# A change to a kernel

A Trainium2 kernel in raw Bass. Each change is traced through the code before it is run; then its result is given, and at the end why.

## The inputs

From the reference program:

~~~python
kernel_name = 'mk_seq_preln_d1_jaxref_r4_6e9f82'
~~~

The reference program's inputs, by name, type and shape:

~~~text
L0_attn_u: float32 [4, 2048, 256]
L0_attn_W_in: float32 [1024, 256]
L0_attn_b_in: float32 [1024]
L0_attn_W_x: float32 [48, 512]
L0_attn_b_x: float32 [48]
L0_attn_W_dt: float32 [512, 16]
L0_attn_b_dt: float32 [512]
L0_attn_A_log: float32 [512, 16]
L0_attn_D: float32 [512]
L0_attn_W_out: float32 [256, 512]
L0_attn_b_out: float32 [256]
L0_ffn_Wg: float32 [4, 256]
L0_ffn_bg: float32 [4]
L0_ffn_Wi: float32 [1024, 256]
L0_ffn_Wo: float32 [256, 1024]
L0_ffn_A: float32 [4, 4, 256]
L0_ffn_B: float32 [4, 1024, 4]
~~~

## The kernel

This version passes the check below. Parts that the changes do not touch are left out, as marked.

~~~python
from contextlib import ExitStack
import concourse.bass as bass
from concourse import mybir
F32 = mybir.dt.float32
F32R = mybir.dt.float32r
ALU = mybir.AluOpType
ACT = mybir.ActivationFunctionType
AX = mybir.AxisListType.X
P = 128
BATCH, SEQ, D = 4, 2048, 256
DI, NS, RANK = 512, 16, 16
FF, NE, LR = 1024, 4, 4
T = 512
NC = BATCH * SEQ // T
TT = T // P
KD = D // P
M = DI // P
J = P // 32
KG = NS // 4
STEPS = M * KG
UNITS = STEPS * J
NF = FF // P
# ... lines 23 to 303 left out
    rows = [[[x.strip() for x in part.split(",") if x.strip()] for part in row.split("|")] for row in table]
# ... lines 305 to 337 left out
        for j, part in enumerate(row):
# ... lines 339 to 347 left out
    letter = name[0]
    if letter == "F":
        engine, by = "dve" if c == NC and when == "post" else "act", name
    elif letter == "K":
        engine, by = "dve", name
    elif letter == "C":
        engine, by = "act", "C1"
    elif letter == "E":
        engine, by = "dve", "S" + name[1]
    elif letter == "H":
        engine, by = "dve", f"H{LAST_H}"
    else:
        engine, by = "act", {"J": "S"}.get(letter, letter) + name[1]
    for s, row in enumerate(tables(c)[engine]):
        for j, part in enumerate(row):
# ... lines 363 to 368 left out
        free, bank = [x - UNITS for x in free], {}
# ... lines 370 to 401 left out
def block_program(nc, u, w_in, b_in, w_x, b_x, w_dt, b_dt, a_log, d_skip, w_out, b_out, w_ga, b_g, w_i, w_o,
                  lora_b, ident_in, nsum_in, tri_in, out):
    with ExitStack() as ctx:
        def sb(name, shape, dt=F32):
            return ctx.enter_context(nc.sbuf_tensor(name, shape, dt))
        def sem(name):
            return ctx.enter_context(nc.semaphore(name))
# ... lines 409 to 418 left out
        ident = sb("ident", [P, P])
# ... lines 420 to 424 left out
        b_x_sb = sb("b_x_sb", [P, 1])
# ... lines 426 to 432 left out
        xin = sb("xin", [P, TT, D])
        xn_t = [sb(f"xn_t{i}", [P, KD, T]) for i in range(2)]
        x_t = [sb(f"x_t{i}", [P, M, T]) for i in range(2)]
        dbc = sb("dbc", [P, T])
        dt_st = sb("dt_st", [P, T], F32R)
        z_dt = sb("z_dt", [P, 2, T])
        e_dt = sb("e_dt", [P, 2, T])
# ... lines 440 to 443 left out
        b_rep = sb("b_rep", [P, KG, T])
        c_rep = sb("c_rep", [P, KG, T])
        dt_rep = [sb(f"dt_rep{i}", [P, J, T]) for i in range(2)]
        dx_rep = [sb(f"dx_rep{i}", [P, J, T]) for i in range(2)]
        hs = [sb(f"hs{i}", [P, J, T]) for i in range(4)]
# ... lines 449 to 459 left out
        st1 = sb("st1", [P, TT, 6])
        mv1 = sb("mv1", [P, TT, 2])
        rs1 = sb("rs1", [P, TT])
        nt1 = sb("nt1", [P, TT])
# ... lines 464 to 481 left out
        decay = ctx.enter_context(nc.psum_tensor("decay", [P, J, T], F32))
        y_ps = ctx.enter_context(nc.psum_tensor("y_ps", [P, T], F32))
        banks = [ctx.enter_context(nc.psum_tensor(f"bank{i}", [P, 512], F32)) for i in range(BANKS)]
        banks += [decay[:, j, :] for j in range(J)] + [y_ps]
        filled = [sem(f"filled{i}") for i in range(len(banks))]
        freed = [sem(f"freed{i}") for i in range(len(banks))]
        (w_first, w_later, zeroed, a_ready, raw_rounded, weights_split, xin_loaded, ln1_part, ln1_root, ln1_newton, xn_ready,
         dt_hi, exp_dt, log_dt, delta_ready, dx_ready, bc_stored, ln2_var, ln1_halved,
         ln2_halved) = (sem(n) for n in (
            "w_first", "w_later", "zeroed", "a_ready", "raw_rounded", "weights_split", "xin_loaded", "ln1_part", "ln1_root",
            "ln1_newton", "xn_ready", "dt_hi", "exp_dt", "log_dt", "delta_ready", "dx_ready",
            "bc_stored", "ln2_var", "ln1_halved", "ln2_halved"))
        rep_stored = [sem(f"rep_stored{m}") for m in range(M)]
        dt_loaded = [sem(f"dt_loaded{i}") for i in range(2)]
        dx_loaded = [sem(f"dx_loaded{i}") for i in range(2)]
        b_loaded = [sem(f"b_loaded{k}") for k in range(KG)]
        c_loaded = [sem(f"c_loaded{k}") for k in range(KG)]
        (decay_ready, input_ready, scan_done, state_kept, prod_vector, prod_pool, nsum_done, gated_ready,
         bound_z, exp_z, log_z, sig_ready) = (sem(n) for n in (
            "decay_ready", "input_ready", "scan_done", "state_kept", "prod_vector", "prod_pool", "nsum_done",
            "gated_ready", "bound_z", "exp_z", "log_z", "sig_ready"))
        (xr_loaded, ln2_part, ln2_root, ln2_newton, x2_ready, router, router_exp, r1_ready,
         z2_ready) = (sem(n) for n in (
            "xr_loaded", "ln2_part", "ln2_root", "ln2_newton", "x2_ready", "router", "router_exp",
            "r1_ready", "z2_ready"))
        sp_turn, dve_turn, last_sums = sem("sp_turn"), sem("dve_turn"), sem("last_sums")
        skip_ready, bound_ready = sem("skip_ready"), sem("bound_ready")
        mask_step, second_step, weight_step = sem("mask_step"), sem("second_step"), sem("weight_step")
        weights_ready = sem("weights_ready")
# ... lines 511 to 516 stand in the diff
            return len(V_PAIRS) * c + V_PAIRS.index((s, h)) + 1
        def pool_products(c, s):
            return len(POOL_STEPS) * c + POOL_STEPS.index(s) + 1
        out_stored = [sem(f"out_stored{t}") for t in range(TT)]
        block = ctx.enter_context(nc.Block())
        def at_least(eng, s, value):
            if not (isinstance(value, int) and value <= 0):
# ... lines 524 to 526 left out
        def is_last(q):
            return isinstance(q, int) and q == NC - 1
# ... lines 529 to 534 left out
        def wait_read(eng, c, when, letter, numbers, own=None):
            latest = {}
            for n in numbers:
                b, count = used(f"{letter}{n}", c, AHEAD[when])
                order = used(f"{letter}{n}", c if isinstance(c, int) else LOOP_FROM, AHEAD[when])[1]
# ... lines 540 to 556 left out
        def newton(eng, g, i, q):
            rs, nt, nw, root, steps, halved = ((rs1, nt1, nw1, ln1_root, ln1_newton, ln1_halved) if i == 1
# ... lines 559 to 561 left out
            g.tensor_tensor(nw[:, 1], nw[:, 0], nw[:, 3], ALU.mult).then_inc(steps, 1)
            eng.wait_ge(steps, NEWTON_STEPS * q + 1)
            g.tensor_tensor(nw[:, 2], nw[:, 1], consts[:, 1], ALU.add).then_inc(steps, 1)
            eng.wait_ge(steps, NEWTON_STEPS * q + 2)
            g.tensor_tensor(rs[:], rs[:], nw[:, 2], ALU.mult).then_inc(steps, 1)
            eng.wait_ge(steps, NEWTON_STEPS * q + 3)
            g.tensor_tensor(nt[:], nw[:, 4], rs[:], ALU.mult).then_inc(steps, 1)
        raw_lora = hs[2][:].rearrange("p a t -> p (a t)").rearrange("p (a t) -> p a t", a=2)
        raw_b_out = hs[3][:, 0, 0:D]
        first_loads = ((w_in_sb[:], w_in), (ident[:], ident_in), (b_in_sb[:], b_in), (high_z[:], b_in[:, M:2 * M]),
                       (w_x_sb[:], w_x), (b_x_sb[:], b_x), (hs[1][:, 0, :], w_dt), (b_dt_sb[:], b_dt),
# ... lines 573 to 575 left out
        def wait_first(eng):
            eng.wait_ge(w_first, 16 * len(first_loads))
        def wait_later(eng):
# ... lines 579 to 585 stand in the diff
                sp.dma_start(dst, src).then_inc(w_later, 16)
            def load_rep(c, m):
                for kind, dst, loaded in ((1, dx_rep, dx_loaded), (0, dt_rep, dt_loaded)):
                    for n in range(4):
                        sp.dma_start(dst[m % 2][32 * n:32 * n + 32, :, :],
                                     rep_dram[kind, m].rearrange("(j d) t -> d j t", j=J)).then_inc(loaded[m % 2], 16)
            def load_bc(which, k):
                dst, s = ((b_rep, b_loaded), (c_rep, c_loaded))[which]
                for n in range(4):
                    sp.dma_start(dst[32 * n:32 * n + 32, k, :],
                                 bc_dram[which, 4 * k + n:4 * k + n + 1, :].to_broadcast([32, T])).then_inc(s[k], 16)
            def waits(*needs):
                for s_, at in needs:
                    at_least(sp, s_, at)
                    if not isinstance(at, int):
                        sp.sem_inc(sp_turn, 1)
# ... lines 602 to 605 left out
                b, count = used(name, c, ahead)
                return freed[b], count
            def store_rep(c, pair):
                back = [(loaded[i], 128 * c - (64 if pair == 0 else 0)) for loaded in (dt_loaded, dx_loaded) for i in range(2)]
                waits(*back, (delta_ready, 2 * c + pair + 1), (dx_ready, 2 * c + pair + 1))
                for i in (1, 0) if isinstance(c, int) and c == 0 and pair == 0 else range(2):
                    for kind, src in ((1, z_dt), (0, e_dt)):
                        sp.dma_start(rep_dram[kind, 2 * pair + i], src[:, i, :]).then_inc(rep_stored[2 * pair + i], 16)
            def chunk_rows(dram, c):
                return dram[bass.ds(c, 1)]
            def store_out(t, when, job, c, par):
                dst = chunk_rows(out, chunk_of(c, when))
                waits(read_by(f"K{t}", c, AHEAD[when]), (out_stored[t], 16 * chunk_of(c, when)))
                sp.dma_start(dst[:, t * P:(t + 1) * P, :].rearrange("o p d -> p (o d)"),
                             x1[odd_of(par, when)][:, t, :]).then_inc(out_stored[t], 16)
            def body(c, par, parts):
                def past(m):
                    return (decay_ready, UNITS * c + KG * J * m), (input_ready, STEPS * c + KG * m)
# ... lines 624 to 627 left out
                for s in range(STEPS):
# ... lines 629 to 636 left out
                    if "pre" in parts and s == 2 and (not isinstance(c, int) or c + 2 < NC):
                        src = chunk_rows(u, c + 2)
                        waits(filled_by("A1", c, 1))
                        sp.dma_start(xin[:], src.rearrange("o (t p) d -> p (o t) d", p=P)).then_inc(xin_loaded, 16)
# ... lines 641 to 649 left out
                    if "main" in parts and s == 11:
                        src = chunk_rows(u, c)
# ... lines 652 to 658 left out
                    if "main" in parts and "pre" in parts and s >= 12:
                        if s == 12:
                            waits((bc_stored, 32 * (c + 2)))
                        waits((input_ready, STEPS * c + s + 1))
# ... lines 663 to 673 left out
            sweep(sp, body)
            for t in range(TT):
                sp.wait_ge(out_stored[t], 16 * NC)
        @block.tensor
        def _(pe):
            def warm(turns):
                for _ in range(turns):
# ... lines 681 to 695 stand in the diff
            def wait_scans(b):
                if b < BANKS + J:
                    h = (b - BANKS) // 2
# ... lines 699 to 702 left out
            def job_pe(letter, i, when, job, c, par):
                q, odd = chunk_of(c, when), odd_of(par, when)
                if letter == "C" and i == 1:
                    if isinstance(c, int) and c < 0:
                        pe.wait_ge(weights_split, 1)
                    pe.wait_ge(dt_hi, q + 1)
                    pe.matmul(banks[used("C0", c, AHEAD[when])[0]][:], neg_id[:], dt_st[:], start=False, stop=True,
                              skip_group_check=True).then_inc(dt_rest, 1)
                    return
                if letter == "S":
                    t, half = divmod(i, 2)
                    pe.wait_ge(r1_ready, NP * q + i + 1)
                    pe.matmul(banks[used(f"J{i}", c, AHEAD[when])[0]][:], low_t[64:128, t * P:(t + 1) * P],
# ... lines 716 to 718 left out
                early = {"Y": "F", "Z": "J"}.get(letter)
# ... lines 720 to 729 left out
                if letter in "AG":
                    pe.wait_ge(xn_ready if letter == "A" else x2_ready, TT * (q + 1))
                    src = xin if letter == "A" else xr
                    for t in range(TT):
                        mm = pe.transpose(ps[:, t * P:(t + 1) * P], src[:, t, i * P:(i + 1) * P], ident[:])
                elif letter in "BE":
# ... lines 736 to 738 left out
                    for k in range(KD):
                        mm = pe.matmul(ps[:], w_in_sb[:, k, col:col + P], xn_t[odd][:, k, :], start=k == 0, stop=k == KD - 1)
                elif letter == "C":
                    for k in range(M):
                        needs("B", k)
                        mm = pe.matmul(ps[:], w_x_sb[:, k, :], x_t[odd][:, k, :], start=k == 0, stop=k == M - 1)
                elif letter == "D":
                    needs("C", 0)
                    mm = pe.matmul(ps[:], w_dt_st[:, i * P:(i + 1) * P], dt_st[:], start=True, stop=True)
# ... lines 748 to 752 left out
                elif letter in "YF":
# ... lines 754 to 764 left out
                    mm = pe.matmul(ps[:, cols], ones[:], b_out_st[:], start=False, stop=True, skip_group_check=is_last(q))
                elif letter == "H":
                    w = NE + NE * LR
                    needs("G", 0, 1)
                    for t in range(TT):
                        for k in range(KD):
                            mm = pe.matmul(ps[:, t * w:(t + 1) * w], x2_t[odd][:, k, t * P:(t + 1) * P], w_ga_sb[:, k, :],
                                           start=k == 0, stop=k == KD - 1)
                elif letter == "I":
                    needs("H", 0)
                    for t in range(TT):
                        mm = pe.transpose(ps[:, t * P:(t + 1) * P], pk[:, t].rearrange("p a b c d -> p (a b c d)"), ident[:])
                elif letter in "ZJ":
# ... lines 778 to 789 left out
                    mm = pe.matmul(ps[:], low_t[0:64, t * P:(t + 1) * P], lora_st[0:64, cols], start=False, stop=True,
                                   skip_group_check=is_last(q))
                elif letter == "T":
                    if is_last(q):
                        pe.wait_ge(last_sums, i + 1)
                        for f in range(4):
                            mm = pe.transpose(ps[:, f * P:(f + 1) * P], r1[i % 2][:, f * P:(f + 1) * P], ident[:])
                    else:
                        wait_read(pe, c, when, "J", [i], own=b)
                        for f in range(4):
                            for r in (r1, r2):
                                mm = pe.matmul(ps[:, f * P:(f + 1) * P], r[i % 2][:, f * P:(f + 1) * P], ident[:],
                                               start=r is r1, stop=r is r2, is_transpose=True)
                elif letter == "K":
                    needs("T", 2 * i, 2 * i + 1)
                    for f in range(NF):
                        mm = pe.matmul(ps[:, 0:D], r_t[:, f, :], w_o_sb[:, f, :], start=f == 0, stop=f == NF - 1)
# ... lines 807 to 812 stand in the diff
                    pe.wait_ge(prod_vector, vector_products(c, s, 0))
                    pe.wait_ge(prod_pool, pool_products(c, s))
                else:
                    pe.wait_ge(prod_vector, vector_products(c, s, 1))
                for j in range(J):
                    mm = pe.matmul(y_ps[32 * j:32 * j + 32, :], nsum[:], hs[s % 4][:, j, :], start=k == 0,
                                   stop=k == KG - 1, skip_group_check=True)
                mm.then_inc(nsum_done, 1)
                if k == 1:
                    pe.matmul(y_ps[:], skip[:, m, :], x_t[odd][:, m, :], start=False, stop=False, skip_group_check=True)
            def body(c, par, parts):
                if isinstance(c, int) and c == 0:
# ... lines 825 to 838 left out
        def _(act):
            nc.scalar.preload_act_table_set("natural_log_exp_and_others")
            act.wait_ge(zeroed, 1)
            def rates():
                nc.scalar.activation(a_sb[:], a_sb[:], ACT.Exp).then_inc(a_ready, 1)
                act.wait_ge(a_ready, 1)
                nc.scalar.mul(a_sb[:], a_sb[:], -1.0).then_inc(a_ready, 1)
                act.wait_ge(a_ready, 2)
            def first_block():
                wait_read(act, -1, "pre", "D", (0,))
# ... lines 849 to 858 stand in the diff
                    at_least(act, filled[b], count)
            def job_act(letter, i, when, job, c, par):
                q, odd = chunk_of(c, when), odd_of(par, when)
                big = not isinstance(q, int)
                if letter == "A":
                    if i == 0 and isinstance(c, int) and c < 0:
                        wait_first(act)
# ... lines 866 to 871 stand in the diff
                    nc.scalar.activation(x_t[odd][:, i, :], ps[:], ACT.Identity, bias=b_in_sb[:, i:i + 1]).then_inc(free, 1)
                elif letter == "F":
                    at_least(act, out_stored[i], 16 * (q - 1))
                    ps, free = wait_filled(act, job[:2], c, when)
                    nc.scalar.activation(x1[odd][:, i, :], ps[:, 0:D], ACT.Identity, accum_out=sum2[:, i:i + 1]).then_inc(free, 1)
                elif letter == "P":
# ... lines 878 to 880 left out
                    else:
                        if i == 1:
                            act.wait_ge(ln2_mean, q + 1)
                        for t in (2 * i - 2, 2 * i - 1):
                            last = nc.scalar.activation(xr[:, t, :], x1[odd][:, t, :], ACT.Square, bias=nw2[:, 4, t:t + 1],
                                                        accum_out=sq2[:, t:t + 1])
                        last.then_inc(ln2_var, 1)
                elif letter == "C" and i == 1:
                    act.wait_ge(dt_rest, q + 1)
                    b, _ = used("C0", c, AHEAD[when])
                    nc.scalar.activation(dt_st[64:128], banks[b][64:128], ACT.Identity,
                                         bias=b_x_sb[64:128, 0:1]).then_inc(freed[b], 1)
# ... lines 893 to 904 stand in the diff
                    if isinstance(q, int) and q == 0 and i == 0:
                        first_block()
                elif letter == "L":
                    wait_read(act, c, when, "D", (2 * i, 2 * i + 1))
                    both = slice(1 if isinstance(q, int) and q == 0 and i == 0 else 0, 2)
                    nc.scalar.activation(e_dt[:, both, :], e_dt[:, both, :], ACT.Exp, scale=-1.0).then_inc(exp_dt, 1)
                elif letter == "M":
# ... lines 912 to 920 stand in the diff
                    if i == 0:
                        at_least(act, gated_ready, M * q)
# ... lines 923 to 925 left out
                    nc.scalar.activation(e_gate[:], ps[:], ACT.Relu, bias=high_z[:, i:i + 1]).then_inc(bound_z, 1)
                elif letter == "V":
                    act.wait_ge(bound_z, M * q + i + 1)
                    nc.scalar.activation(e_gate[:], e_gate[:], ACT.Exp, scale=-1.0, bias=bound[:, 0:1]).then_inc(exp_z, 1)
                elif letter == "W":
                    act.wait_ge(exp_z, M * q + i + 1)
                    nc.scalar.activation(e_gate[:], e_gate[:], ACT.Ln, bias=1.0).then_inc(log_z, 1)
# ... lines 933 to 935 left out
                elif letter == "R":
                    mv, rs, nw, root, halved = (mv1, rs1, nw1, ln1_root, ln1_halved) if i == 1 else (mv2, rs2, nw2, ln2_root, ln2_halved)
                    var, over = mv[:, :, 1], 1.0
                    if i == 1:
                        act.wait_ge(ln1_part, 2 * (q + 1))
# ... lines 941 to 947 left out
                    nc.scalar.activation(nw[:, 3], var, ACT.Identity, scale=-0.5 * over, bias=consts[:, 2, 0:1]).then_inc(halved, 1)
                    nc.scalar.activation(rs[:], var, ACT.Ln, scale=over, bias=consts[:, 0, 0:1]).then_inc(root, 1)
# ... lines 950 to 952 left out
                    nc.scalar.activation(nw[:, 0], rs[:], ACT.Square).then_inc(root, 1)
                elif letter in "OQ":
# ... lines 955 to 960 stand in the diff
                    ps, free = wait_filled(act, job[:2], c, when)
                    nc.scalar.copy(x2_t[odd][:, i, :], ps[:]).then_inc(free, 1)
# ... lines 963 to 965 left out
                elif letter == "I":
                    at_least(act, z2_ready, NP * q)
                    ps, free = wait_filled(act, job[:2], c, when)
                    nc.scalar.activation(low_t[:], ps[:], ACT.Identity).then_inc(free, 1)
                elif letter == "J":
# ... lines 971 to 975 left out
                elif letter == "S":
                    act.wait_ge(z2_ready, NP * q + i + 1)
                    b, _ = used(f"J{i}", c, AHEAD[when])
                    nc.scalar.activation(r2[i % 2][:], banks[b][:], ACT.Relu,
                                         scale=wgt[odd][:, 1, i // 2:i // 2 + 1]).then_inc(freed[b], 1)
                elif letter == "T":
                    wait_moved(f"K{(i // 2 - 1) % TT}", i, job, c, when)
                    ps, free = wait_filled(act, job[:2], c, when)
                    nc.scalar.copy(r_t[:, 4 * (i % 2):4 * (i % 2) + 4, :].rearrange("p f t -> p (f t)"), ps[:]).then_inc(free, 1)
            def body(c, par, parts):
                for s in range(STEPS):
                    m, k = divmod(s, KG)
                    for j in range(J):
                        if j in (0, 2) and s >= 1 and "main" in parts:
                            keep_state(c, par % BATCH, s - 1, j // 2)
# ... lines 991 to 1006 stand in the diff
                    act.wait_ge(scan_done, UNITS * c + J * (s + 1))
                    last = hs[s % 4][:, js, T - 1]
                else:
                    act.wait_ge(prod_vector, vector_products(c, s, h))
                    last = decay[:, js, T - 1]
                nc.scalar.copy(state[:, b, J * s + 2 * h:J * s + 2 * h + 2], last).then_inc(state_kept, 1)
            sweep(act, body)
        @block.vector
        def _(dve):
# ... lines 1016 to 1020 left out
            def split_weights(st, raw, done):
                v.tensor_copy(st[:], raw).then_inc(raw_rounded, 1)
                dve.wait_ge(raw_rounded, done)
                for lo in (32, 96):
                    last = v.tensor_tensor(st[lo:lo + 32], raw[lo:lo + 32], st[lo:lo + 32].bitcast(F32), ALU.subtract)
                last.then_inc(weights_split, 1)
            def spread_skip():
                v.tensor_scalar(high_z[:], high_z[:], BOUND, None, ALU.add).then_inc(bound_ready, 1)
                for m in range(M):
                    last = v.tensor_scalar(skip[:, m, :], ident[:], d_sb[:, m:m + 1], None, ALU.mult)
                last.then_inc(skip_ready, 1)
            def split_lora(st, raw, done):
                for choice in range(2):
                    half = slice(64 * choice, 64 * choice + 64)
                    last = v.tensor_copy(st[half], raw[half, choice])
                last.then_inc(raw_rounded, 1)
                dve.wait_ge(raw_rounded, done)
                for choice in range(2):
                    rest = slice(64 * choice + 32, 64 * choice + 64)
                    last = v.tensor_tensor(st[rest], raw[rest, choice], st[rest].bitcast(F32), ALU.subtract)
                last.then_inc(weights_split, 1)
# ... lines 1042 to 1047 stand in the diff
                    dve.sem_inc(dve_turn, 1)
                    for t in range(TT):
                        last = v.bn_aggr(mv[:, t, :], st[:, t, :])
                last.then_inc(part, 1)
# ... lines 1052 to 1059 stand in the diff
                        wait_read(dve, c, when, "F", range(TT))
                    stats(i, x1[odd], st2, mv2, ln2_part, 0)
                elif letter == "S":
# ... lines 1063 to 1065 left out
                    v.scalar_tensor_tensor(out=silu[:], in0=banks[b][:], scalar=b_in_sb[:, M + i:M + i + 1], in1=e_gate[:],
                                           op0=ALU.add, op1=ALU.mult).then_inc(freed[b], 1)
                elif letter == "Y":
                    wait_read(dve, c, when, "E", (i,))
                    dve.wait_ge(nsum_done, STEPS * q + KG * (i + 1))
                    v.tensor_tensor(gated[odd][:, i, :], y_ps[:], silu[:], ALU.mult).then_inc(gated_ready, 1)
                elif letter == "F":
# ... lines 1073 to 1077 left out
                    v.tensor_tensor(x1[odd][:, i, :], ps[:, cols], xr[:, i, :], ALU.add).then_inc(free, 1)
                elif letter == "K":
                    ps, free = wait_filled(dve, job[:2], c, when)
                    v.tensor_tensor(x1[odd][:, i, :], ps[:, 0:D], x1[odd][:, i, :], ALU.add).then_inc(free, 1)
# ... lines 1082 to 1084 left out
                    weigh_choices(i, q, odd)
                elif letter == "R":
                    wait_read(dve, c, when, "J", (i,))
# ... lines 1088 to 1093 stand in the diff
                z = ps[:, 0:TT * w].rearrange("p (t w) -> p t w", t=TT)
                low = z[:, :, NE:].rearrange("p t (e r) -> p t e r", e=NE)
                lgp = ps[:, 80:96].rearrange("p (t e) -> p t e", t=TT)
# ... lines 1097 to 1101 left out
                if i == 0:
                    dve.wait_ge(filled[b], count)
                    v.tensor_tensor(lg[:], z[:, :, 0:NE], b_g_sb[:], ALU.add)
                    last = v.tensor_tensor(lgp, z[:, :, 0:NE], b_g_sb[:], ALU.add)
                else:
                    dve.wait_ge(mask_step, LAST_H * q + i)
                if i == 1:
                    v.tensor_reduce(mx[:], lg[:], AX, ALU.max)
                    v.tensor_tensor(gtp, lgp.unsqueeze(2).to_broadcast([P, TT, NE, NE]),
                                    lg[:].unsqueeze(3).to_broadcast([P, TT, NE, NE]), ALU.is_gt)
                    last = v.tensor_tensor(eqp, lgp.unsqueeze(2).to_broadcast([P, TT, NE, NE]),
                                           lg[:].unsqueeze(3).to_broadcast([P, TT, NE, NE]), ALU.is_equal)
                elif i == 2:
                    v.tensor_tensor(lm[:, :, 0:NE], lgp, mx[:].unsqueeze(2).to_broadcast([P, TT, NE]), ALU.subtract)
                    last = v.tensor_tensor(eq[:], eqp, tri[:], ALU.mult)
                elif i == 3:
                    last = v.tensor_tensor(gt[:], gtp, eq[:], ALU.add)
                elif i == 4:
                    last = v.tensor_reduce(rank, gt[:], AX, ALU.add)
                elif i == 5:
                    for a in range(2):
                        last = v.tensor_scalar(sel[:, a], rank, float(a), None, ALU.is_equal)
                elif i == 6:
# ... lines 1125 to 1127 left out
                    last = v.tensor_tensor(msk[:, :, 0], low, sel[:, 0].unsqueeze(3).to_broadcast([P, TT, NE, LR]), ALU.mult)
                elif i == 7:
                    v.tensor_reduce(second, own2[:], AX, ALU.add)
                    last = v.tensor_tensor(msk[:, :, 1], low, change[:].unsqueeze(3).to_broadcast([P, TT, NE, LR]), ALU.mult)
                elif i >= 8:
# ... lines 1133 to 1135 left out
                    if i == 8:
                        v.tensor_tensor(lm[:, :, NE], second, mx[:], ALU.subtract).then_inc(router, 1)
                        last = v.tensor_copy(parts_[:, :, :, 0].bitcast(F32R), flat.unsqueeze(2).to_broadcast(both))
                    else:
                        last = v.tensor_tensor(parts_[:, :, :, 1], flat.unsqueeze(2).to_broadcast(both), parts_[:, :, :, 0],
                                               ALU.subtract)
                last.then_inc(freed[b] if i == LAST_H else mask_step, 1)
            def weigh_choices(i, q, odd):
                if i == 0:
                    dve.wait_ge(router_exp, q + 1)
                    v.tensor_reduce(sm[:], pexp[:, :, 0:NE], AX, ALU.add).then_inc(weight_step, 1)
# ... lines 1147 to 1149 left out
            def times_c(c, s, h):
# ... lines 1151 to 1153 left out
                dve.wait_ge(scan_done, UNITS * c + J * s + 2 * h + 2)
                if s < KG and h == 0:
                    dve.wait_ge(c_loaded[k], 64 * (c + 1))
                v.tensor_tensor(hs[s % 4][:, js, :], decay[:, js, :], c_rep[:, k, :].unsqueeze(1).to_broadcast([P, 2, T]),
# ... lines 1158 to 1165 stand in the diff
                kept = j >= 2 and s in POOL_STEPS
                n = J * s + j
# ... lines 1168 to 1186 stand in the diff
                        wait_first(dve)
                        v.tensor_scalar(neg_id[:], ident[:], -1.0, None, ALU.mult)
                        split_weights(w_dt_st, hs[1][:, 0, :], 1)
                        spread_skip()
                        wait_later(dve)
                        v.tensor_scalar(ones[:], ident[:], 0.0, 1.0, ALU.mult, ALU.add)
                        split_weights(b_out_st, raw_b_out, 2)
                        split_lora(lora_st, raw_lora, 3)
                    for j in range(J):
# ... lines 1196 to 1200 left out
                                times_c(c, s, 0)
                        if j == 0 and s == 0 and "post" in parts:
                            times_c(c - 1, STEPS - 1, 1)
# ... lines 1204 to 1209 stand in the diff
        def _(pool):
            def job_pool(letter, i, when, job, c, par):
                q, odd = chunk_of(c, when), odd_of(par, when)
                g = nc.gpsimd
                if letter == "U":
                    pool.wait_ge(delta_ready, 2 * q + i + 1)
                    g.tensor_tensor(z_dt[:], e_dt[:], x_t[odd][:, 2 * i:2 * i + 2, :], ALU.mult).then_inc(dx_ready, 1)
                elif letter == "O":
                    newton(pool, g, i, q)
                elif letter == "W":
                    pool.wait_ge(second_step, q + 1)
                    g.tensor_tensor(wgt[odd][:, 1], pexp[:, :, NE], wgt[odd][:, 0], ALU.mult).then_inc(weights_ready, 1)
                elif letter == "V":
                    pool.wait_ge(log_dt, 2 * q + i + 1)
# ... lines 1224 to 1233 stand in the diff
            def times_c(c, s):
                if s not in POOL_STEPS:
                    return
                k = s % KG
                pool.wait_ge(scan_done, UNITS * c + J * (s + 1))
# ... lines 1239 to 1241 left out
                nc.gpsimd.tensor_tensor(hs[s % 4][:, 2:4, :], hs[s % 4][:, 2:4, :],
                                        c_rep[:, k, :].unsqueeze(1).to_broadcast([P, 2, T]), ALU.mult).then_inc(prod_pool, 1)
            def body(c, par, parts):
                for s in range(STEPS):
# ... lines 1246 to 1252 left out
                    if s == 0 and "post" in parts:
                        times_c(c - 1, STEPS - 1)
                    for job in side("pool", c, s, 0, parts):
# ... lines 1256 to 1262 stand in the diff
    import numpy as _np
    import concourse.bacc as _bacc
    from concourse import mybir as _mybir
# ... lines 1266 to 1286 left out
    a_log = x["L0_attn_A_log"].reshape(M, J, 32, KG, 4).transpose(4, 2, 0, 3, 1).reshape(P, UNITS)
# ... lines 1288 to 1304 left out
~~~

## The check

Each version is built for the chip and then run in the instruction-level simulator with its race detector on. The run must end, and the outputs must be finite and agree with the reference within bounds. A version can fail by a data race, a semaphore race, a deadlock, NaN or inf, wrong values, a read of memory that it has not written, or a refusal by the build. The simulator fills memory that was never written with NaN and refuses most reads of bytes that still belong to an earlier tile.

## Change 1, to the kernel above

~~~diff
--- before.py
+++ after.py
@@ -511,6 +511,7 @@
         ln2_mean, dt_rest = sem("ln2_mean"), sem("dt_rest")
         first_exp, first_log, first_delta, first_dx, first_filled, first_input = (sem(n) for n in (
             "first_exp", "first_log", "first_delta", "first_dx", "first_filled", "first_input"))
+        xin_first, first_spread, first_kept = sem("xin_first"), sem("first_spread"), sem("first_kept")
         WARM = 14
         NEWTON_STEPS = 4
         def vector_products(c, s, h):
@@ -579,7 +580,9 @@
             eng.wait_ge(w_later, 16 * len(later_loads))
         @block.sync
         def _(sp):
-            sp.dma_start(xin[:], u[0].rearrange("(t p) d -> p t d", p=P)).then_inc(xin_loaded, 16)
+            rows = u[0].rearrange("(t p) d -> p t d", p=P)
+            sp.dma_start(xin[:, 0:2, :], rows[:, 0:2, :]).then_inc(xin_first, 16)
+            sp.dma_start(xin[:, 2:4, :], rows[:, 2:4, :]).then_inc(xin_loaded, 16)
             for dst, src in first_loads:
                 sp.dma_start(dst, src).then_inc(w_first, 16)
             for dst, src in later_loads:
@@ -681,15 +684,20 @@
                     pe.matmul(y_ps[:, 0:256], state[:].rearrange("p b n -> p (b n)")[:, 0:P],
                               state[:].rearrange("p b n -> p (b n)"), start=True, stop=True)
             def spread_first():
-                for kind, ready, src in ((0, first_delta, e_dt), (1, first_dx, z_dt)):
-                    pe.wait_ge(ready, 1)
-                    for j in range(J):
-                        if kind == 1:
-                            pe.wait_ge(dt_loaded[0], 16 * (j + 1))
-                        for n in range(4):
-                            mm = pe.matmul(decay[32 * n:32 * n + 32, j, :], ident[:, 32 * j:32 * j + 32], src[:, 0, :],
-                                           start=True, stop=True)
-                        mm.then_inc(first_filled, 1)
+                def spread(dst, src, j):
+                    for n in range(4):
+                        mm = pe.matmul(dst[32 * n:32 * n + 32, :], ident[:, 32 * j:32 * j + 32], src[:, 0, :],
+                                       start=True, stop=True)
+                    return mm
+                pe.wait_ge(first_delta, 1)
+                for j in range(J):
+                    spread(decay[:, j, :], e_dt, j).then_inc(first_filled, 1)
+                    if j == 0:
+                        pe.wait_ge(first_dx, 1)
+                    else:
+                        pe.wait_ge(first_input, j)
+                        pe.wait_ge(dx_loaded[0], 16 * j)
+                    spread(y_ps[:], z_dt, j).then_inc(first_spread, 1)
             pe.wait_ge(zeroed, 1)
             warm(WARM)
             wait_first(pe)
@@ -807,6 +815,8 @@
                 mm.then_inc(filled[b], 1)
             def sum_states(c, s, odd):
                 m, k = divmod(s, KG)
+                if isinstance(c, int) and c == 0 and s == 0:
+                    pe.wait_ge(dx_loaded[0], 64)
                 if k == 0:
                     at_least(pe, gated_ready, M * c + m)
                 if s in POOL_STEPS:
@@ -849,10 +859,13 @@
                 nc.scalar.activation(e_dt[:, 0, :], e_dt[:, 0, :], ACT.Exp, scale=-1.0).then_inc(first_exp, 1)
                 act.wait_ge(first_exp, 1)
                 nc.scalar.activation(e_dt[:, 0, :], e_dt[:, 0, :], ACT.Ln, bias=1.0).then_inc(first_log, 1)
-            def keep_first():
-                for j in range(J):
-                    act.wait_ge(first_filled, j + 1)
-                    nc.scalar.copy(dt_rep[0][:, j, :], decay[:, j, :]).then_inc(dt_loaded[0], 16)
+            def keep_first(j):
+                act.wait_ge(first_filled, j + 1)
+                nc.scalar.copy(dt_rep[0][:, j, :], decay[:, j, :]).then_inc(first_kept, 1)
+                act.wait_ge(first_kept, j + 1)
+            def keep_dx(j):
+                act.wait_ge(first_spread, j + 1)
+                nc.scalar.copy(dx_rep[0][:, j, :], y_ps[:]).then_inc(dx_loaded[0], 16)
             def wait_moved(name, i, job, c, when):
                 b, count = used(name, c, AHEAD[when] - (i < 2))
                 if b != used(job[:2], c, AHEAD[when])[0]:
@@ -866,6 +879,8 @@
                     ps, free = wait_filled(act, job[:2], c, when)
                     nc.scalar.copy(xn_t[odd][:, i, :], ps[:]).then_inc(free, 1)
                 elif letter == "B":
+                    if i == 0 and isinstance(c, int) and c < 0:
+                        rates()
                     at_least(act, gated_ready, M * (q - 2) + i + 1 if big or q >= 2 else 0)
                     at_least(act, dx_ready, 2 * (q - 1) if big or q >= 2 else 0)
                     ps, free = wait_filled(act, job[:2], c, when)
@@ -893,12 +908,12 @@
                 elif letter == "C":
                     at_least(act, bc_stored, 32 * q)
                     ps, _ = wait_filled(act, job[:2], c, when)
+                    nc.scalar.activation(dt_st[:], ps[:], ACT.Identity, bias=b_x_sb[:, 0:1]).then_inc(dt_hi, 1)
                     nc.scalar.activation(dbc[:], ps[:], ACT.Identity, bias=b_x_sb[:, 0:1])
-                    nc.scalar.activation(dt_st[:], ps[:], ACT.Identity, bias=b_x_sb[:, 0:1]).then_inc(dt_hi, 1)
                 elif letter == "D":
                     at_least(act, rep_stored[(i + 2) % M], 32 * (q + i // 2))
                     if isinstance(q, int) and q == 0 and i == 2:
-                        act.wait_ge(first_filled, 2 * J)
+                        act.wait_ge(first_spread, J)
                     ps, free = wait_filled(act, job[:2], c, when)
                     nc.scalar.activation(z_dt[:, i % 2, :], ps[:], ACT.Relu, bias=b_dt_sb[:, i:i + 1])
                     nc.scalar.activation(e_dt[:, i % 2, :], ps[:], ACT.Abs, bias=b_dt_sb[:, i:i + 1]).then_inc(free, 1)
@@ -912,9 +927,6 @@
                     act.wait_ge(exp_dt, 2 * q + i + 1)
                     both = slice(1 if isinstance(q, int) and q == 0 and i == 0 else 0, 2)
                     nc.scalar.activation(e_dt[:, both, :], e_dt[:, both, :], ACT.Ln, bias=1.0).then_inc(log_dt, 1)
-                    if isinstance(q, int) and q == 0 and i == 0:
-                        keep_first()
-                        rates()
                 elif letter == "E":
                     if i == 0:
                         act.wait_ge(bound_ready, 1)
@@ -955,6 +967,8 @@
                     src, dst, rs, nt, newton, done = ((xin, xin, rs1, nt1, ln1_newton, xn_ready) if letter == "O"
                                                       else (x1[odd], xr, rs2, nt2, ln2_newton, x2_ready))
                     act.wait_ge(newton, NEWTON_STEPS * (q + 1))
+                    if letter == "O" and i >= 2 and isinstance(q, int) and q == 0:
+                        return
                     nc.scalar.activation(dst[:, i, :], src[:, i, :], ACT.Identity, scale=rs[:, i:i + 1],
                                          bias=nt[:, i:i + 1]).then_inc(done, 1)
                 elif letter == "G":
@@ -991,16 +1005,21 @@
                         if j in (0, 2) and s == 0 and "post" in parts:
                             keep_state(c - 1, (par - 1) % BATCH, STEPS - 1, j // 2)
                         if "main" in parts:
-                            if j == 0 and k == 0:
+                            first = isinstance(c, int) and c == 0 and s == 0
+                            if j == 0 and k == 0 and not first:
                                 act.wait_ge(dt_loaded[m % 2], 128 * c + 64 * (m // 2 + 1))
-                            if isinstance(c, int) and c == 0 and s == 0:
-                                act.wait_ge(dx_loaded[0], 16 * (j + 1))
+                            if first:
+                                keep_first(j)
                             if j in (0, 2):
                                 at_least(act, state_kept, 2 * (STEPS * c + s) - 1 + j // 2)
                             nc.scalar.activation(decay[:, j, :], dt_rep[m % 2][:, j, :], ACT.Exp,
                                                  scale=a_sb[:, J * s + j:J * s + j + 1]).then_inc(decay_ready, 1)
+                            if first:
+                                keep_dx(j)
                         for job in side("act", c, s, j, parts):
                             job_act(*job, c, par)
+                if isinstance(c, int) and c < 0:
+                    act.sem_inc(dt_loaded[0], 64)
             def keep_state(c, b, s, h):
                 js = slice(2 * h, 2 * h + 2)
                 if h == 1 and s in POOL_STEPS:
@@ -1042,6 +1061,8 @@
             def stats(i, src, st, mv, part, turn):
                 if i == 0:
                     for t in range(TT):
+                        if part is ln1_part and isinstance(turn, int) and turn == 0 and t == 2:
+                            dve.wait_ge(xin_loaded, 16)
                         last = v.bn_stats(st[:, t, :], src[:, t, :])
                 else:
                     dve.wait_ge(part, 2 * turn + 1)
@@ -1052,8 +1073,13 @@
             def job_dve(letter, i, when, job, c, par):
                 q, odd = chunk_of(c, when), odd_of(par, when)
                 if letter == "N":
+                    if isinstance(q, int) and q == 1:
+                        return
                     if i == 0:
-                        dve.wait_ge(xin_loaded, 16 * (q + 1))
+                        if isinstance(q, int) and q == 0:
+                            dve.wait_ge(xin_first, 16)
+                        else:
+                            dve.wait_ge(xin_loaded, 16 * (q + 1))
                     stats(i, xin, st1, mv1, ln1_part, q)
                 elif letter == "P":
                     if i == 0:
@@ -1088,6 +1114,11 @@
                     v.tensor_tensor(r1[i % 2][:], r1[i % 2][:], r2[i % 2][:], ALU.add).then_inc(last_sums, 1)
                 elif letter == "O":
                     newton(dve, v, i, q)
+                    if i == 1:
+                        dve.wait_ge(ln1_newton, NEWTON_STEPS)
+                        for t in (2, 3):
+                            v.tensor_scalar(xin[:, t, :], xin[:, t, :], rs1[:, t:t + 1], nt1[:, t:t + 1], ALU.mult,
+                                            ALU.add).then_inc(xn_ready, 1)
             def route(i, c, when, q):
                 b, count = used("H0", c, AHEAD[when])
                 ps, w = banks[b], NE + NE * LR
@@ -1158,8 +1189,7 @@
                                 ALU.mult).then_inc(prod_vector, 1)
             def scan(c, b, s, j):
                 if isinstance(c, int) and c == 0 and s == 0:
-                    if j in (0, 2):
-                        dve.wait_ge(first_input, 1 + j // 2)
+                    first_product(j)
                 elif j == 0:
                     dve.wait_ge(input_ready, STEPS * c + s + 1)
                 dve.wait_ge(decay_ready, UNITS * c + J * s + j + 1)
@@ -1168,19 +1198,17 @@
                 v.tensor_tensor_scan(hs[s % 4][:, j, :] if kept else decay[:, j, :], decay[:, j, :], hs[s % 4][:, j, :],
                                      state[:, b, n:n + 1], ALU.mult, ALU.add).then_inc(scan_done, 1)
             def first_step():
-                for m, log, delta, dx in ((0, first_log, first_delta, first_dx), (1, log_dt, delta_ready, dx_ready)):
-                    dve.wait_ge(log, 1)
-                    v.tensor_tensor(e_dt[:, m, :], e_dt[:, m, :], z_dt[:, m, :], ALU.add).then_inc(delta, 1)
-                    dve.wait_ge(delta, 1)
-                    v.tensor_tensor(z_dt[:, m, :], e_dt[:, m, :], x_t[0][:, m, :], ALU.mult).then_inc(dx, 1)
-                dve.wait_ge(b_loaded[0], 64)
-                for h in range(2):
-                    for j in (2 * h, 2 * h + 1):
-                        dve.wait_ge(first_filled, J + j + 1)
-                        v.tensor_copy(dx_rep[0][:, j, :], decay[:, j, :]).then_inc(dx_loaded[0], 16)
-                    dve.wait_ge(dx_loaded[0], 32 * (h + 1))
-                    v.tensor_tensor(hs[0][:, 2 * h:2 * h + 2, :], dx_rep[0][:, 2 * h:2 * h + 2, :],
-                                    b_rep[:, 0, :].unsqueeze(1).to_broadcast([P, 2, T]), ALU.mult).then_inc(first_input, 1)
+                dve.wait_ge(first_log, 1)
+                v.tensor_tensor(e_dt[:, 0, :], e_dt[:, 0, :], z_dt[:, 0, :], ALU.add).then_inc(first_delta, 1)
+                dve.wait_ge(first_delta, 1)
+                v.tensor_tensor(z_dt[:, 0, :], e_dt[:, 0, :], x_t[0][:, 0, :], ALU.mult).then_inc(first_dx, 1)
+            def first_product(j):
+                if j == 0:
+                    dve.wait_ge(b_loaded[0], 64)
+                dve.wait_ge(first_spread, j + 1)
+                last = v.tensor_tensor(hs[0][:, j, :], y_ps[:], b_rep[:, 0, :], ALU.mult)
+                last.then_inc(first_input, 1)
+                dve.wait_ge(first_input, j + 1)
             def body(c, par, parts):
                 for s in range(STEPS):
                     if "main" not in parts and "pre" in parts and s == 2:
@@ -1204,6 +1232,9 @@
                         for job in side("dve", c, s, j, parts):
                             job_dve(*job, c, par)
                 if "main" not in parts and "pre" in parts:
+                    dve.wait_ge(xin_loaded, 32)
+                    stats(0, xin, st1, mv1, ln1_part, 1)
+                    stats(1, xin, st1, mv1, ln1_part, 1)
                     first_step()
             sweep(dve, body)
         @block.gpsimd
@@ -1224,10 +1255,17 @@
                     g.tensor_tensor(e_dt[:], e_dt[:], z_dt[:], ALU.add).then_inc(delta_ready, 1)
             def times_b(c, par, s):
                 m, k = divmod(s, KG)
-                if k == 0 or (isinstance(c, int) and c == 0 and s == 1):
+                first = isinstance(c, int) and c == 0 and s == 1
+                if k == 0:
                     pool.wait_ge(dx_loaded[m % 2], 128 * c + 64 * (m // 2 + 1))
                 if m == 0:
                     pool.wait_ge(b_loaded[k], 64 * (c + 1))
+                if first:
+                    for j in range(J):
+                        pool.wait_ge(dx_loaded[0], 16 * (j + 1))
+                        last = nc.gpsimd.tensor_tensor(hs[1][:, j, :], dx_rep[0][:, j, :], b_rep[:, 1, :], ALU.mult)
+                    last.then_inc(input_ready, 1)
+                    return
                 at_least(pool, nsum_done, STEPS * c + s - 3)
                 nc.gpsimd.tensor_tensor(hs[s % 4][:], dx_rep[m % 2][:], b_rep[:, k, :].unsqueeze(1).to_broadcast([P, J, T]),
                                         ALU.mult).then_inc(input_ready, 1)
@@ -1256,7 +1294,10 @@
                         job_pool(*job, c, par)
                 if "main" not in parts and "pre" in parts:
                     pool.wait_ge(weights_split, 3)
-                    pool.wait_ge(first_input, 2)
+                    pool.wait_ge(log_dt, 1)
+                    nc.gpsimd.tensor_tensor(e_dt[:, 1, :], e_dt[:, 1, :], z_dt[:, 1, :], ALU.add).then_inc(delta_ready, 1)
+                    pool.wait_ge(delta_ready, 1)
+                    nc.gpsimd.tensor_tensor(z_dt[:, 1, :], e_dt[:, 1, :], x_t[0][:, 1, :], ALU.mult).then_inc(dx_ready, 1)
                     pool.sem_inc(input_ready, 1)
             sweep(pool, body)
 def kernel(**inputs):
~~~

### Trace

1. The hunks, in order.
 - New semaphores xin_first, first_spread and first_kept.
 - SP splits the chunk 0 load of xin: rows 0:2 increment xin_first, rows 2:4 increment xin_loaded.
 - spread_first sends dt to the decay banks and dx to the single bank y_ps, four turns.
 - sum_states at c=0, s=0 waits dx_loaded[0] >= 64.
 - ACT keep_first becomes per-j, and keep_dx is added, reading y_ps.
 - ACT B0 at c<0 runs rates(), which leaves job M.
 - ACT C swaps the dt_st and dbc activations.
 - ACT D2 waits first_spread J instead of first_filled 2J.
 - ACT O skips t=2,3 for q=0, and DVE O1 does them.
 - ACT body interleaves keep_first and keep_dx, and adds 64 to dt_loaded[0] at c<0.
 - DVE stats and N handle xin halves and chunk 1 at the end of the prelude.
 - DVE scan uses first_product(j), reading y_ps. first_step keeps only m=0.
 - Pool times_b gets a first case for s=1, and its prelude does m=1.

2. Load split. xin_loaded is 16 after the second half and 32 after the chunk 1 load. DVE for q=0 waits xin_first 16, and at t=2 `dve.wait_ge(xin_loaded, 16)`. The prelude tail waits xin_loaded 32. SP's chunk 1 load follows `waits(filled_by("A1", c, 1))`, so the transposes of chunk 0 have read xin. The counts hold.

3. Statistics for q=1. ln1_part takes 2 from chunk 0, then stats(0,..,1) makes 3, stats(1,..,1) waits 2*1+1 = 3 and makes 4. ACT R waits 2*(1+1) = 4. Is mv1 still being read for q=0 when it is overwritten? The DVE's O1 waits its Newton steps earlier on the same queue, and those follow ACT's R, but the opening waits of newton are left out.

4. xn_ready. For q=0 ACT gives two increments (t=0,1) and DVE two (t=2,3), and PE waits TT*1 = 4, so all four are needed. The DVE operands are SBUF fp32 with [P,1] scalars, which is legal. Whether DVE gets O1 for any other chunk lies in the left-out tables. If it does not, only chunk 0 is affected.

5. First-step dt. PE spreads j=0 into decay[:,0,:] and first_filled = 1. ACT keep_first(0) waits 1, copies to dt_rep[0], increments first_kept and waits 1, then Exp writes decay[:,0,:]. The read and the write of that bank are on ACT with the wait between. PE's later writes go to other decay banks. At j=3 first_filled = 4. dt_rep[0] gets its semaphore total of 64 from `act.sem_inc(dt_loaded[0], 64)`, while the copies no longer raise it. For c=0, m=2 ACT waits 64*(2//2+1) = 128, needing SP's 64 more, as SP's store_rep accounting of multiples of 64 assumes.

6. First-step dx. PE waits first_dx 1 and writes y_ps for j=0. For j=1 it waits first_input 1 and dx_loaded[0] 16, that is both readers of the previous contents. At j=3 it waits 3 and 48. So write after read is ordered, and sum_states at s=0 waits dx_loaded[0] 64 before it writes y_ps, with first_input 4 reached through scan and the products.
 Deadlock? DVE j=0 waits first_spread 1, increments first_input, then waits decay_ready 1 from ACT. ACT gives decay_ready 1 before keep_dx(0). PE then goes on. No cycle appears.

7. Do the two readers of y_ps meet? ACT: `act.wait_ge(first_spread, j + 1)` then `nc.scalar.copy(dx_rep[0][:, j, :], y_ps[:])`. DVE: `dve.wait_ge(first_spread, j + 1)` then a tensor_tensor with y_ps[:]. Both cover the whole bank and all four quadrants, released by the same increment. ACT does not wait first_input, and DVE does not wait dx_loaded. The Trainium skill's page on PSUM says that ScalarE-read against VectorE-read on one bank and quadrant also raises PSUM_COLLISION. Nothing orders the pair, so this is a bank conflict. At j=0 ACT is likely to be later, because it first does its copy and Exp.

8. ACT C swap. After the change ACT issues, on ps = banks[C0]:
 `activation(dt_st[:], ps[:], ...).then_inc(dt_hi, 1)` and then `activation(dbc[:], ps[:], ...)`.
 Who waits on dt_hi? PE's C1: `pe.wait_ge(dt_hi, q + 1)` then `pe.matmul(banks[used("C0", c, AHEAD[when])[0]][:], neg_id[:], dt_st[:], start=False, ...)`. That writes the same bank in full, [P, 512].
 With q=0: dt_hi becomes 1 when the dt_st activation completes. At that point ACT starts or is still running the dbc read of 512 columns, and PE may start its accumulating write. Before the change the increment was on the second of the two reads, so both preceded the matmul.

9. Is there another order between the dbc read and that matmul? In C1, PE waits only weights_split 1 at c<0 and dt_hi. weights_split comes from DVE's split_weights, which has no link to dbc. Chunks q>=1 have dt_hi alone. The dbc activation carries no increment at all in the new order. ACT C1 comes later on the ACT queue and waits dt_rest, which is downstream of the matmul, so it cannot hold the matmul back. The pair is therefore unordered for every chunk: an ACT read against a PE write at the same bytes. If the write wins for some columns, dbc holds the remainder after the subtraction instead of the B and C values, so the data would be wrong as well.
 The write to dbc followed by the bc store is a second point: the SP wait on that store is in left-out lines. If it leans on dt_hi or dt_rest, it too lost its order. That cannot be settled here.

10. Remaining places. rates() in B0 at c<0 waits zeroed earlier and touches a_sb only; whether the a_log load is covered depends on wait_first in A0, whose load list is partly left out. Pool's first case in times_b waits dx_loaded[0] 16*(j+1) and writes hs[1], where raw w_dt was staged; it follows weights_split 3 in the prelude. Pool m=1 waits log_dt 1 and delta_ready 1, then increments dx_ready, matching store_rep's count of 1. Its operands are all SBUF.

11. Weighing. The fault met first is in chunk 0's C job: the dbc read of bank C0 is not ordered with the PE accumulation released by dt_hi, and no printed wait closes it. The unordered ACT and DVE reads of y_ps come later and are the same kind. Both are accesses to PSUM that nothing orders, and the race detector is expected to report the first one before any value is compared.

Verdict before the run: it fails with a data race (chance of passing: 4 in 100).

### Result

The version failed with a data race.

~~~text
PsumBankConflict: PSUM bank conflict (core 0): PE WRITE(bank1) and the earlier Activation READ(bank1) both use PSUM bank 6, partitions 0-31, and nothing orders them: the earlier instruction is Activation instruction #17 and engine PE is only synchronized with Activation instructions through #16.
Prior Instruction I-7637 : ACT Activation out=[dt.float32@dbc_set:[[512, 128], [1, 512]]] in=[dt.float32@bank1_set:[[512, 128], [1, 512]], dt.float32@b_x_sb_set:[[1, 128], [1, 1]], 1, 0] func=ActivationFunctionType.Identity 
Current Instruction I-2308 :  PE Matmult wait:S[dt_hi]>=1 out=[dt.float32@bank1_set:[[512, 128], [1, 512]]] in=[dt.float32r@dt_st_set:[[512, 128], [1, 512]], dt.float32r@neg_id_set:[[128, 128], [1, 128]]] start_tensor_calc=False stop_tensor_calc=True tile_size=(128, 128) tile_position=(0, 0)  update:S[dt_rest]++1
~~~

## Trying a fix

Steps 8 and 9 found it: Activation #17 is the dbc read of bank1; dt_hi covers only #16. The increment belongs on the second read. The y_ps readers (step 7) need an order too, and Pool's dx_ready no longer covers DVE's z_dt[:, 0, :], which store_rep stores.

~~~diff
--- before.py
+++ after.py
@@ -909,6 +909,6 @@
                     at_least(act, bc_stored, 32 * q)
                     ps, _ = wait_filled(act, job[:2], c, when)
-                    nc.scalar.activation(dt_st[:], ps[:], ACT.Identity, bias=b_x_sb[:, 0:1]).then_inc(dt_hi, 1)
-                    nc.scalar.activation(dbc[:], ps[:], ACT.Identity, bias=b_x_sb[:, 0:1])
+                    nc.scalar.activation(dt_st[:], ps[:], ACT.Identity, bias=b_x_sb[:, 0:1])
+                    nc.scalar.activation(dbc[:], ps[:], ACT.Identity, bias=b_x_sb[:, 0:1]).then_inc(dt_hi, 1)
                 elif letter == "D":
                     at_least(act, rep_stored[(i + 2) % M], 32 * (q + i // 2))
@@ -1207,4 +1207,5 @@
                     dve.wait_ge(b_loaded[0], 64)
                 dve.wait_ge(first_spread, j + 1)
+                dve.wait_ge(dx_loaded[0], 16 * (j + 1))
                 last = v.tensor_tensor(hs[0][:, j, :], y_ps[:], b_rep[:, 0, :], ALU.mult)
                 last.then_inc(first_input, 1)
@@ -1298,4 +1299,5 @@
                     nc.gpsimd.tensor_tensor(e_dt[:, 1, :], e_dt[:, 1, :], z_dt[:, 1, :], ALU.add).then_inc(delta_ready, 1)
                     pool.wait_ge(delta_ready, 1)
+                    pool.wait_ge(first_dx, 1)
                     nc.gpsimd.tensor_tensor(z_dt[:, 1, :], e_dt[:, 1, :], x_t[0][:, 1, :], ALU.mult).then_inc(dx_ready, 1)
                     pool.sem_inc(input_ready, 1)
~~~

The matmul now follows both reads of bank1. DVE reads y_ps after ACT's copy, which needs only the spread and earlier ACT work; the next spread already waited for both readers, so no cycle appears. Pool's dx_ready now follows DVE's first_dx. The remaining risk lies in left-out lines: where D2 waits for first_spread, whether SP loads chunk 1 before store_rep, and whether an early job still holds y_ps. Chance of passing: 62 in 100.

The patched version passed the check.

The pass confirms that the C0 pair is ordered. The patch cures that fault: `dt_hi` now follows both reads, which gives up its earlier rise. DVE's product also waits for ACT's copy, and Pool's m=1 product for `first_dx`, more than row 1 needs. No run tested these two hunks alone, so neither is proven necessary, and the patched version was not run on a chip. The forecast's open risks lie in left-out lines.

## Why change 1 failed

The deciding rule is the message's "nothing orders them": a semaphore orders a later writer only behind what precedes its increment. Before the change the `dbc` read stood first, and ACT's strict FIFO queue (the Trainium skill's page on PSUM) put it before the increment on `dt_st`.

A run on a chip could go wrong too: that page reports error 1004 and mostly wrong data for colliding readers, and `dbc` could read sums after the subtraction.

The trace in hindsight. The forecast was right. Steps 8 and 9 decided it, and they hold: `dt_hi` rises on the first of two reads and is the one wait of C1 that could have held the matmul behind them.

Step 7's pair was unordered in the failing code, though no run reported it: ACT and DVE read `y_ps` on the same `first_spread` count. In the patched version DVE waits `dx_loaded[0]` at `16 * (j + 1)` first.

Step 10 stopped at the count. Pool's `dx_ready` of 1 vouched for m=1 alone, while DVE writes `z_dt[:, 0, :]` under `first_dx`, so the store of row 0 had no printed order: likely a race, not shown by a run. The patched version makes Pool wait for `first_dx`.

Steps 3, 4 and 10, and step 9's doubt on the bc store, rested partly on left-out lines. The failing result settles the C0 pair alone.

To carry over. When accesses of one engine that share a completion increment are reordered, check that each access the next writer must follow still stands at or before the instruction that carries the increment, or that another wait covers it.
